# A change to a kernel

A Trainium2 kernel in raw Bass. Each change is traced through the code before it is run; then its result is given, and at the end why.

## The inputs

From the reference program:

~~~python
kernel_name = 'mk_seq_postln_d1_jaxref_r8_73ab13'
~~~

The reference program's inputs, by name, type and shape:

~~~text
L0_attn_x: float32 [2, 1024, 256]
L0_attn_qkv: float32 [256, 768]
L0_attn_o_proj: float32 [256, 256]
L0_attn_gamma: float32 [256]
L0_attn_beta: float32 [256]
L0_ffn_wq: float32 [256, 2048]
L0_ffn_bq: float32 [2048]
L0_ffn_wk: float32 [256, 2048]
L0_ffn_bk: float32 [2048]
L0_ffn_wv: float32 [256, 2048]
L0_ffn_bv: float32 [2048]
L0_ffn_wo: float32 [2048, 256]
L0_ffn_bo: float32 [256]
L0_ffn_ln1_w: float32 [256]
L0_ffn_ln1_b: float32 [256]
L0_ffn_ln2_w: float32 [256]
L0_ffn_ln2_b: float32 [256]
L0_ffn_w_gate: float32 [256, 4]
L0_ffn_we1: float32 [4, 256, 256]
L0_ffn_be1: float32 [4, 256]
L0_ffn_we2: float32 [4, 256, 256]
L0_ffn_be2: float32 [4, 256]
~~~

## The kernel

This version passes the check below. Parts that the changes do not touch are left out, as marked.

~~~python
from contextlib import ExitStack
import numpy as np
import concourse.bass as bass
from concourse import mybir
F32 = mybir.dt.float32
F32R = mybir.dt.float32r
BF16 = mybir.dt.bfloat16
ALU = mybir.AluOpType
ACT = mybir.ActivationFunctionType
AX = mybir.AxisListType
P = 128
BATCH, T, D = 2, 1024, 256
NT = T // P
KD = D // P
HEADS, HD = 16, 128
PAIRS = HEADS // 2
EXPERTS, INNER = 4, 256
EPS = 1e-5
CH = 512
NC = T // CH
TC = CH // P
# ... lines 22 to 24 left out
ROOT_SCALE = float(HD ** -0.25)
# ... lines 26 to 43 left out
VALUES = values_of(LAST) + 1
QK_JC = ((0, 0), (1, 0), (0, 1), (1, 1))
TG = [[i + 1] if i < 4 else [4, i - 3] for i in range(NT)]
LN_VECTORS = (0, 0, 1, 1, 2, 2)
# ... lines 48 to 53 stand in the diff
        self.sem, self.step, self.signalled = sem, step, 0
        self.place = {key: n for n, key in enumerate(order)}
    def at(self, *key):
        return (self.place[key] + 1) * self.step
    def up(self, *key):
        assert self.place[key] == self.signalled, key
        self.signalled += 1
        return self.step
class Steps:
    def __init__(self, sem):
        self.sem, self.n = sem, 0
# ... lines 65 to 67 left out
def build(nc, A):
    with ExitStack() as ctx:
        def sb(name, shape, dt=F32):
            return ctx.enter_context(nc.sbuf_tensor(name, shape, dt))
        def sem(name):
            return ctx.enter_context(nc.semaphore(name))
        def event(name, order, step=1):
            return Event(sem(name), list(order), step)
        spill = nc.dram_tensor("x1_rows", (BATCH, T, D), F32).ap()
        ps_s = ctx.enter_context(nc.psum_tensor("ps_s", [P, 4, CH], F32))
        ps_t = ctx.enter_context(nc.psum_tensor("ps_t", [P, 2, CH], F32))
        ps_m = ctx.enter_context(nc.psum_tensor("ps_m", [P, 2, CH], F32))
        ident = sb("ident", [P, P])
        causal = sb("causal", [P, T], BF16)
        minus_half = sb("minus_half", [P, 2 * TC])
        zero = sb("zero", [P, 1])
        held = sb("held", [P, 1])
        rope = sb("rope", [P, 2, T])
        cos_t, sin_t = rope[:, 0, :], rope[:, 1, :]
        x1_back = rope[:, :, :].rearrange("p a (t d) -> p (a t) d", d=D)
# ... lines 88 to 92 left out
        w_gate = sb("w_gate", [P, KD, EXPERTS])
# ... lines 94 to 102 left out
        acc = sb("acc", [P, BATCH, NT, D])
# ... lines 104 to 111 left out
        prob_s = sb("prob_s", [P, 10 * P])
        prob_b = sb("prob_b", [P, 2, T])
        out_st = prob_b[:, :, :].rearrange("p a (t d) -> p (a t) d", d=D)
# ... lines 115 to 117 left out
        be2 = work[:, 4:6, :].rearrange("p a (e n) -> p (a e) n", n=D)
# ... lines 119 to 135 left out
        var = sb("var", [P, NC, 2, TC])
        recip = sb("recip", [P, NC, TC])
        rstd = sb("rstd", [P, NC, 2, TC])
# ... lines 139 to 153 left out
        comb = sb("comb", [P, BATCH, NT, EXPERTS])
# ... lines 155 to 181 left out
        be2_ld = sem("be2_ld")
# ... lines 183 to 196 left out
        tail_rows_done = sem("tail_rows_done")
        rows_end = event("rows_end", [(*key, t) for key in jobs if key[0] >= END_JOB for t in range(TC)])
# ... lines 199 to 207 left out
        x1_added = event("x1_added", chunks)
# ... lines 209 to 247 left out
        rinv_done = event("rinv_done", [(u, c) for u in range(UNITS) for c in range(NC)])
# ... lines 249 to 258 left out
        gated = event("gated", [(b,) for b in range(BATCH)])
        mid_mm = event("mid_mm", mids)
        gelu_done = event("gelu_done", mids)
        mid_hi_done = event("mid_hi_done", mids)
# ... lines 263 to 270 stand in the diff
        def rows_event(job):
            return rows_dve if job in (0, 1, 4) else rows_act
        def hT_event(job):
# ... lines 274 to 280 left out
        def score_range(i):
            if i < 4:
                return slice(i * CH, i * CH + (i + 1) * P)
            width = (i + 1) * P // 2
            middle = i % 2 * 2 * CH + CH
            return slice(middle - width, middle + width)
        all_scores = ps_s[:, :, :].rearrange("p a n -> p (a n)")
        def probs(i):
            if i < 4:
                first = (0, 1, 3, 6)[i] * P
                return prob_s[:, first:first + (i + 1) * P]
            return prob_b[:, i % 2, 0:(i + 1) * P]
        def transposed(i, j):
            first = 4 * j + (4 if i < 4 else 0)
            return slice(first, first + TG[i][j]), slice(i % 4 * P, (i % 4 + 1) * P)
        def t_bank(u, i, j):
            return ps_t[:, t_mm.place[u, i, j] % 2, :]
        def vec_bank(m):
# ... lines 299 to 304 stand in the diff
            return whole[:, e * CH:(e + 1) * CH]
        def we1_part(n, e, k):
            return flat((qk_hi, qk_lo)[n][:, 0])[:, (2 * e + k) * INNER:(2 * e + k + 1) * INNER]
# ... lines 308 to 326 left out
        def _(pe):
# ... lines 328 to 347 left out
            def product(out, lhs, rhs, first, last):
                for k, (x, y) in enumerate(((0, 0), (0, 1), (1, 0))):
                    ins = pe.matmul(out, lhs[x], rhs[y], start=first and k == 0, stop=last and k == 2)
                return ins
# ... lines 352 to 367 left out
            def fold_product(m):
# ... lines 369 to 373 left out
                for i in range(KD):
                    for d in range(KD):
                        part = slice(d * D + i * P, d * D + (i + 1) * P)
# ... lines 377 to 401 left out
            def project_q(u, x):
# ... lines 403 to 405 left out
                if u < 2:
# ... lines 407 to 410 left out
                    for k in range(KD):
                        if x % 2 == 0 and not u:
                            pe.wait_ge(hT_lo_dve.sem, hT_lo_dve.at(0, c, k))
                        part = slice(j * P, (j + 1) * P)
# ... lines 415 to 467 left out
            def transposes(u, i):
# ... lines 469 to 471 left out
                for j, size in enumerate(TG[i]):
# ... lines 473 to 475 left out
                    for k in range(size):
                        part = slice((4 * j + k) * P, (4 * j + k + 1) * P)
# ... lines 478 to 491 left out
            def outputs(u, c):
# ... lines 493 to 496 left out
                tiles = TC * (c + 1)
# ... lines 498 to 506 left out
            def out_project(u, c, g):
# ... lines 508 to 513 left out
                for t in range(2):
                    tile = slice((2 * g + t) * P, (2 * g + t + 1) * P)
                    last = product(out[:, t * D:(t + 1) * D], (oT_hi[:, tile], oT_lo[:, tile]),
                                   (wo_hi[:, h, :], wo_lo[:, h, :]), True, True)
                last.then_inc(wo_mm.sem, wo_mm.up(u, c, g))
            def bias_row():
                out = take_bank("bob")
                pe.wait_ge(bv_lo_done, 1)
                pe.matmul(out[:, 0:D], ones[:, :], bv_hi[:, :], start=True, stop=False)
                pe.matmul(out[:, 0:D], ones[:, :], bv_lo[:, :], start=False, stop=True).then_inc(bob_mm, 1)
            def gate_logits(b, c):
# ... lines 525 to 528 left out
                for t in range(TC):
                    for k in range(KD):
                        last = pe.matmul(out[:, t * EXPERTS:(t + 1) * EXPERTS], hf[:, k, t * P:(t + 1) * P],
                                         w_gate[:, k, :], start=(k == 0), stop=(k == KD - 1))
                last.then_inc(gate_mm.sem, gate_mm.up(b, c))
            def expert_in(b, u):
                c, e = u // EXPERTS, u % EXPERTS
# ... lines 536 to 539 left out
                for i in range(2):
                    out = take_bank("mid", b, 2 * u + i)
                    part = slice(i * P, (i + 1) * P)
                    for k in range(KD):
                        last = product(out, (we1_part(0, e, k)[:, part], we1_part(1, e, k)[:, part]),
                                       hT(b, k, slice(c * CH, (c + 1) * CH)), k == 0, k == KD - 1)
                    last.then_inc(mid_mm.sem, mid_mm.up(b, 2 * u + i))
            def expert_out(b, u):
                e = u % EXPERTS
                if b == 0 and u < EXPERTS:
                    pe.wait_ge(we_lo.sem, we_lo.at(2, e))
                pe.wait_ge(mid_lo_done.sem, mid_lo_done.at(b, 2 * u + 1))
                for g in range(2):
                    n = 2 * u + g
                    if 16 * b + n >= 4:
                        pe.wait_ge(mixed.sem, 16 * b + n - 3)
                    elif n == 0:
# ... lines 557 to 566 stand in the diff
                fold_weight(1)
                vectors(0)
                warm(0)
                warm(1)
# ... lines 571 to 832 left out
        def _(act):
            def load_weights(m):
                cols = slice(2 * D, 3 * D) if m else slice(0, 2 * D)
                act.dma_start(qkv_st[:, :, cols],
                              A["L0_attn_qkv"].rearrange("(k p) n -> p k n", p=P)[:, :, cols]).then_inc(w_attn_ld[m], 16)
            def load_norm(row, name):
                act.dma_start(norm_st[row:row + 2, :], A[name].rearrange("(r n) -> r n", n=P)).then_inc(norm_ld, 16)
            def double(b, c):
                act.wait_ge(rows_dve.sem, rows_dve.at(b, c, TC - 1))
                x = flat(acc[:, b, tiles_of(c), :])
                act.activation(x, x, ACT.Copy, scale=2.0).then_inc(doubled.sem, doubled.up(b, c))
            def load_proj():
                act.dma_start(op_st, A["L0_attn_o_proj"].rearrange("(k p) n -> p k n", p=P)).then_inc(op_ld, 16)
# ... lines 846 to 851 left out
            def high_fold(m):
                act.wait_ge(fold_mm.sem, fold_mm.at(m))
                dst = (pT_hi[:, 0, :], pT_hi[:, 1, :], pT_hi[:, 2, :], flat(wo_hi[:, :, :]), flat(wv_hi[:, :, :]))[m]
                act.activation(dst, m_bank("fold", m), ACT.Identity,
                               scale=S1_SCALE if m == 0 else 1.0).then_inc(fold_hi.sem, fold_hi.up(m))
            def ln_affine(job, c):
# ... lines 858 to 860 left out
                for k in range(KD):
# ... lines 862 to 869 left out
                    src = m_bank("ln", job, c, k) if job else ps_s[:, KD * c + k, :]
                    act.activation(hf[:, k, :], src, ACT.Identity, bias=ln_b[:, m, k:k + 1],
                                   scale=ln_w[:, m, k:k + 1]).then_inc(ln_f.sem, ln_f.up(job, c, k))
                    if job:
                        act.activation(hT_hi[:, b, k, c * CH:(c + 1) * CH], src, ACT.Identity, bias=ln_b[:, m, k:k + 1],
                                       scale=ln_w[:, m, k:k + 1]).then_inc(hT_hi_act.sem, hT_hi_act.up(job, c, k))
            def ln_rows(job, c):
# ... lines 877 to 881 left out
                for t in range(TC):
                    if job in (2, 3):
                        act.wait_ge(ln_x1.sem, ln_x1.at(job, c, t))
                        ins = act.activation(rows[:, t, :], acc[:, b, TC * c + t, :], ACT.Identity, bias=zero[:, 0:1],
                                             scale=rstd[:, c, 1, t:t + 1])
                    else:
# ... lines 888 to 893 stand in the diff
                    act.wait_ge(stored[c].sem, stored[c].at(0))
                for t in range(TC):
                    ins = act.activation(out_st[:, TC * c + t, :], acc[:, b, TC * c + t, :], ACT.Identity,
                                         bias=nmr[:, c, t:t + 1], scale=rstd[:, c, 0, t:t + 1])
                    ins.then_inc(rows_end.sem, rows_end.up(END_JOB + b, c, t))
# ... lines 899 to 903 left out
            def add_bias(u, x):
# ... lines 905 to 912 left out
                act.activation(qb[:, x % 2, :], m_bank("q", u, x), ACT.Identity,
                               bias=bqk[:, j, head_:head_ + 1]).then_inc(qb_done.sem, qb_done.up(u, x))
# ... lines 915 to 919 left out
            def high_values(s, g):
                act.wait_ge(v_mm.sem, v_mm.at(s, g))
                act.activation(flat(v_hi[:, s % 2, 2 * g:2 * g + 2, :]), m_bank("v", s, g),
                               ACT.Copy).then_inc(v_hi_done.sem, v_hi_done.up(s, g))
            def high_qk_weights(p, h):
# ... lines 925 to 927 left out
                act.activation(wqk_hi[:, h].rearrange("p j k n -> p (j k n)"), wst[:, 0, :], ACT.Copy,
                               scale=ROOT_SCALE).then_inc(wqk_hi_done.sem, wqk_hi_done.up(p, h))
            def high_v_weights(p):
                act.wait_ge(wv_ld.sem, wv_ld.at(p))
                act.wait_ge(v_mm.sem, v_mm.at(2 * p + 1, 3))
                act.activation(flat(wv_hi[:, :, :]), wst[:, 1, :],
# ... lines 934 to 971 left out
            def gelu_mid(b, n):
# ... lines 973 to 977 left out
                act.activation(gelu[:, n % 2, :], m_bank("mid", b, n), ACT.Gelu,
                               bias=be1[:, n // 2 % EXPERTS, n % 2:n % 2 + 1]).then_inc(gelu_done.sem, gelu_done.up(b, n))
            def high_mid(b, n):
                u = n // 2
                act.wait_ge(gelu_done.sem, gelu_done.at(b, n))
                if 8 * b + u >= 2:
                    act.wait_ge(out_mm.sem, 16 * b + 2 * (u - 1))
# ... lines 985 to 1171 left out
            def ends():
# ... lines 1173 to 1263 left out
                gate_exps(1, 1)
                middle(0, 7)
                middle(1, 0)
# ... lines 1267 to 1272 stand in the diff
                middle(1, 6)
                end_rows(0, 1)
                middle(1, 7)
# ... lines 1276 to 1281 left out
        def _(dve):
            def link(ins, links):
                ins.then_inc(links.sem, 1)
                dve.wait_ge(links.sem, links.next())
            def low_fold(m):
                dve.wait_ge(fold_hi.sem, fold_hi.at(m))
                hi = (pT_hi[:, 0, :], pT_hi[:, 1, :], pT_hi[:, 2, :], flat(wo_hi[:, :, :]), flat(wv_hi[:, :, :]))[m]
                lo = (pT_lo[:, 0, :], pT_lo[:, 1, :], pT_lo[:, 2, :], flat(wo_lo[:, :, :]), flat(wv_lo[:, :, :]))[m]
                dve.scalar_tensor_tensor(lo, m_bank("fold", m), S1_SCALE if m == 0 else 1.0, hi.bitcast(F32), ALU.mult,
                                         ALU.subtract).then_inc(fold_lo.sem, fold_lo.up(m))
            def copy_vectors(m):
# ... lines 1293 to 1297 left out
                else:
                    dve.tensor_scalar(flat(bqk[:, :, :]), src[:, n - 2 * HEADS:n], ROOT_SCALE, None, ALU.mult)
                    dve.tensor_copy(vec[:, NORM_ROWS:VEC_ROWS], src[:, 0:n]).then_inc(vec_done, 1)
            def ln_stats(job, c):
                b = job % 2
                for t in range(TC):
                    if t % 2 == 0:
# ... lines 1305 to 1308 left out
                        elif job < END_JOB:
                            dve.wait_ge(bob_added.sem, bob_added.at(b, c))
                        else:
                            dve.wait_ge(mixed.sem, mixed.at(b, 8 * c + 6 + t // 2))
                    last = dve.bn_stats(stats[:, c, t, :], acc[:, b, TC * c + t, :])
                link(last, ln_links)
                dve.tensor_copy(held[:, 0:1], zero[:, 0:1])
# ... lines 1316 to 1318 left out
                last = dve.tensor_scalar(var[:, c, 0, :], mv[:, c, :, 1], EPS, None, ALU.add)
                if job in (2, 3):
                    link(last, ln_links)
                    link(dve.reciprocal(recip[:, c, :], var[:, c, 0, :]), ln_links)
                    link(dve.tensor_tensor(recip[:, c, :], recip[:, c, :], mv[:, c, :, 1], ALU.mult), ln_links)
# ... lines 1324 to 1331 stand in the diff
                dve.tensor_copy(held[:, 0:1], zero[:, 0:1])
# ... lines 1333 to 1344 stand in the diff
            def ln_apply(job, c):
                b = job % 2
                dve.wait_ge(ln_rstd.sem, ln_rstd.at(job, c))
                if job in (2, 3):
                    for t in range(TC):
                        rows_ = acc[:, b, TC * c + t, :]
                        dve.tensor_scalar(rows_, rows_, mv[:, c, t, 0:1], rstd[:, c, 0, t:t + 1], ALU.subtract,
                                          ALU.mult).then_inc(ln_x1.sem, ln_x1.up(job, c, t))
                elif job >= 5:
                    dve.scalar_tensor_tensor(nmr[:, c, :], mv[:, c, :, 0], -1.0, rstd[:, c, 0, :], ALU.mult,
                                             ALU.mult).then_inc(ln_nmr.sem, ln_nmr.up(job, c))
                else:
# ... lines 1357 to 1359 left out
                    for t in range(TC):
                        dve.tensor_scalar(rows[:, t, :], acc[:, b, TC * c + t, :], mv[:, c, t, 0:1], rstd[:, c, 0, t:t + 1],
                                          ALU.subtract, ALU.mult).then_inc(rows_dve.sem, rows_dve.up(job, c, t))
            def split_first(c):
                cols = slice(c * CH, (c + 1) * CH)
# ... lines 1365 to 1370 left out
            def low_first(u, x):
                j, c = QK_JC[x]
                cols = slice(c * CH, (c + 1) * CH)
# ... lines 1374 to 1376 left out
            def rotate(u, x):
# ... lines 1378 to 1385 left out
                dve.scalar_tensor_tensor(qc[:, ring3(u, x), :], m_bank("q", u, x), bqk[:, j, head_:head_ + 1],
                                         cos_t[:, c * CH:(c + 1) * CH], ALU.add,
                                         ALU.mult).then_inc(cos_done.sem, cos_done.up(u, x))
            def low_values(s, g):
                dve.wait_ge(v_hi_done.sem, v_hi_done.at(s, g))
                part = (slice(None), s % 2, slice(2 * g, 2 * g + 2), slice(None))
# ... lines 1392 to 1399 left out
            def add_value_bias(p, h):
                dve.wait_ge(wo_ld.sem, wo_ld.at(p, h))
                scale = bv[:, 2 * p + h:2 * p + h + 1]
                if (p, h) == (0, 0):
                    dve.wait_ge(vec_done, 2)
                    ins = dve.tensor_scalar(bv_sum[:, :], wo_st[:, :], scale, None, ALU.mult)
                else:
                    n = bv_added.place[p, h]
                    dve.wait_ge(bv_added.sem, n)
                    ins = dve.scalar_tensor_tensor(bv_sum[:, :], wo_st[:, :], scale, bv_sum[:, :], ALU.mult, ALU.add)
                ins.then_inc(bv_added.sem, bv_added.up(p, h))
            def add_bias_row():
                dve.wait_ge(bob_mm, 1)
                dve.wait_ge(bo_ld, 16)
                dve.tensor_tensor(bob[:, 0, :], m_bank("bob")[:, 0:D], bo[:, :], ALU.add).then_inc(bob_done, 1)
# ... lines 1415 to 1430 left out
            def invert(u, c):
                dve.wait_ge(exp_done.sem, exp_done.at(u, TC * c + TC - 1))
                dve.reciprocal(rinv[:, u % 2, tiles_of(c)], rsum[:, u % 2, tiles_of(c)]).then_inc(
                    rinv_done.sem, rinv_done.up(u, c))
            def accumulate(u, c, g):
# ... lines 1436 to 1451 left out
                for t in range(2):
                    tile = TC * c + 2 * g + t
                    last = dve.scalar_tensor_tensor(acc[:, b, tile, :], src[:, t * D:(t + 1) * D],
                                                    rinv[:, u % 2, tile:tile + 1], acc[:, b, tile, :], ALU.mult, ALU.add)
                last.then_inc(acc_done.sem, acc_done.up(u, c, g))
            def gate_copy(b, c):
                dve.wait_ge(gate_mm.sem, gate_mm.at(b, c))
                dve.tensor_copy(logit[:, tiles_of(c), :], m_bank("gate", b, c)[:, 0:TC * EXPERTS].rearrange(
                    "p (t e) -> p t e", e=EXPERTS)).then_inc(gate_got.sem, gate_got.up(b, c))
            def gating_1(b):
                wide = [P, NT, EXPERTS]
# ... lines 1463 to 1466 left out
            def gating_2(b):
                wide = [P, NT, EXPERTS]
                dve.wait_ge(gate_exp.sem, gate_exp.at(b, 0))
                link(dve.tensor_reduce(g2[:, :, :], prob4[:, :, :], AX.X, ALU.add), gate_links)
                link(dve.reciprocal(g3[:, :, :], g2[:, :, :]), gate_links)
                link(dve.tensor_tensor(prob4[:, :, :], prob4[:, :, :], g3[:, :, :].to_broadcast(wide), ALU.mult), gate_links)
                for a in range(EXPERTS):
                    if a:
                        last = dve.tensor_tensor(beats[:, :, 0:a, a], prob4[:, :, a:a + 1].to_broadcast([P, NT, a]),
                                                 prob4[:, :, 0:a], ALU.is_gt)
                    if a + 1 < EXPERTS:
                        last = dve.tensor_tensor(beats[:, :, a + 1:, a],
                                                 prob4[:, :, a:a + 1].to_broadcast([P, NT, EXPERTS - 1 - a]),
                                                 prob4[:, :, a + 1:], ALU.is_ge)
                link(last, gate_links)
                link(dve.tensor_reduce(rank[:, :, :], beats[:, :, :, :], AX.X, ALU.add), gate_links)
                dve.tensor_scalar(is1[:, :, :], rank[:, :, :], 0.0, None, ALU.is_equal)
                link(dve.tensor_scalar(is2[:, :, :], rank[:, :, :], 1.0, None, ALU.is_equal), gate_links)
                link(dve.tensor_tensor(rank[:, :, :], prob4[:, :, :], is2[:, :, :], ALU.mult), gate_links)
                dve.tensor_reduce(g4[:, :, :], rank[:, :, :], AX.X, ALU.add)
# ... lines 1487 to 1489 left out
            def gating_3(b):
                wide = [P, NT, EXPERTS]
                dve.wait_ge(gate_exp.sem, gate_exp.at(b, 1))
                link(dve.tensor_scalar(g2[:, :, :], e21[:, :, :], 1.0, None, ALU.add), gate_links)
                link(dve.reciprocal(g3[:, :, :], g2[:, :, :]), gate_links)
                dve.tensor_tensor(is1[:, :, :], is1[:, :, :], g3[:, :, :].to_broadcast(wide), ALU.mult)
# ... lines 1496 to 1516 stand in the diff
                    link(dve.tensor_tensor(halves, halves, be2[:, e:e + 1, :].to_broadcast([P, 2, D]), ALU.add), mix_links)
# ... lines 1518 to 1523 stand in the diff
                    tile = TC * c + 2 * g + t
                    last = dve.scalar_tensor_tensor(acc[:, b, tile, :], bank[:, t * D:(t + 1) * D],
                                                    comb[:, b, tile, e:e + 1], acc[:, b, tile, :], ALU.mult, ALU.add)
                last.then_inc(mixed.sem, mixed.up(b, n))
# ... lines 1528 to 1699 left out
            def ends():
# ... lines 1701 to 1795 left out
                mix(0, 1, 0)
                mix(0, 1, 1)
                gate_copy(1, 0)
                ln_apply(5, 1)
                mix(0, 2, 0)
                gate_copy(1, 1)
                mix(0, 2, 1)
                gating_1(1)
                mix(0, 3, 0)
                mix(0, 3, 1)
                gating_2(1)
                mix(0, 4, 0)
                mix(0, 4, 1)
                ln_stats(6, 0)
                mix(0, 5, 0)
                mix(0, 5, 1)
                mix(0, 6, 0)
                mix(0, 6, 1)
                gating_3(1)
                mix(0, 7, 0)
                ln_apply(6, 0)
                mix(0, 7, 1)
                mix(1, 0, 0)
                mix(1, 0, 1)
                ln_stats(6, 1)
                mix(1, 1, 0)
                mix(1, 1, 1)
                mix(1, 2, 0)
                mix(1, 2, 1)
                ln_apply(6, 1)
                mix(1, 3, 0)
                mix(1, 3, 1)
                mix(1, 4, 0)
                mix(1, 4, 1)
                ln_stats(7, 0)
                ln_apply(7, 0)
                mix(1, 5, 0)
# ... lines 1833 to 1845 stand in the diff
            ends()
        @block.gpsimd
        def _(pool):
            pool.memset(ident[:, :], 0.0)
            pool.memset(zero[:, :], 0.0)
            pool.memset(prob_s[:, 0:P], 0.0)
            pool.memset(causal[:, :], 0.0)
            pool.memset(minus_half[:, :], -0.5).then_inc(const_done, 1)
# ... lines 1854 to 1856 left out
            pool.affine_select(out=prob_s[:, 0:P], in_=prob_s[:, 0:P], compare_op=ALU.is_ge, fill=MASKED,
                               base=0, pattern=[[-1, P]], channel_multiplier=1).then_inc(const_done, 1)
            pool.wait_ge(const_done, 2)
            pool.tensor_copy(causal[:, T - P:T], prob_s[:, 0:P])
            pool.memset(ones[:, :].bitcast(F32), 1.0)
            pool.memset(beats[:, :, :, :], 0.0).then_inc(const_done, 1)
            def ln_power(job, c):
                pool.wait_ge(ln_var.sem, ln_var.at(job, c))
                if 1 <= job <= END_JOB:
                    ready = rows_event(job - 1)
                    pool.wait_ge(ready.sem, ready.at(job - 1, c, TC - 1))
                elif job > END_JOB:
                    pool.wait_ge(rows_end.sem, rows_end.at(job - 1, c, TC - 1))
                n = 2 if job in (2, 3) else 1
                pool.tensor_tensor(flat(rstd[:, c, 0:n, :]), flat(var[:, c, 0:n, :]), minus_half[:, 0:n * TC],
                                   ALU.pow).then_inc(ln_rstd.sem, ln_rstd.up(job, c))
            def tail_power(g):
# ... lines 1874 to 1881 stand in the diff
                for k in range(KD):
                    pool.wait_ge(hT_hi_act.sem, hT_hi_act.at(job, c, k))
                    pool.tensor_tensor(hT_lo[:, b, k, cols], hf[:, k, :], hT_hi[:, b, k, cols].bitcast(F32),
                                       ALU.subtract).then_inc(hT_lo_pool.sem, hT_lo_pool.up(job, c, k))
            def low_v_weights(p):
                pool.wait_ge(wv_hi_done.sem, wv_hi_done.at(p))
                pool.tensor_tensor(flat(wv_lo[:, :, :]), wst[:, 1, :], flat(wv_hi[:, :, :]).bitcast(F32),
# ... lines 1889 to 1893 left out
            def turn(u, x):
# ... lines 1895 to 1898 left out
                pool.tensor_tensor(qs[:, x % 2, :], qs[:, x % 2, :], sin_t[:, c * CH:(c + 1) * CH],
                                   ALU.mult).then_inc(sin_done.sem, sin_done.up(u, x))
                pool.wait_ge(sin_done.sem, sin_done.at(u, x))
                pool.wait_ge(cos_done.sem, cos_done.at(u, x))
                pool.tensor_tensor(qc[:, ring3(u, x), :], qc[:, ring3(u, x), :], qs[:, x % 2, :],
                                   ALU.add).then_inc(rope_done.sem, rope_done.up(u, x))
            def low_qk(u, x):
                j, c = QK_JC[x]
                cols = slice(c * CH, (c + 1) * CH)
# ... lines 1908 to 1914 left out
            def add_row(b, c):
# ... lines 1916 to 1918 left out
                x = acc[:, b, tiles_of(c), :]
                pool.tensor_tensor(x, x, bob[:, :, :].to_broadcast([P, TC, D]),
                                   ALU.add).then_inc(bob_added.sem, bob_added.up(b, c))
            def add_x1(b, c):
                ready = rows_event(4 + b)
                pool.wait_ge(ready.sem, ready.at(4 + b, c, TC - 1))
                pool.wait_ge(x1_ld.sem, x1_ld.at(b))
# ... lines 1926 to 1931 stand in the diff
                pool.tensor_tensor(mid_part(1, u, n % 2), gelu[:, n % 2, :], mid_part(0, u, n % 2).bitcast(F32),
                                   ALU.subtract).then_inc(mid_lo_done.sem, mid_lo_done.up(b, n))
            def low_proj():
# ... lines 1935 to 1991 left out
            def ends():
# ... lines 1993 to 2051 left out
                low_mid(1, 2)
                low_mid(1, 3)
                low_mid(1, 4)
                low_mid(1, 5)
# ... lines 2056 to 2061 stand in the diff
                low_mid(1, 10)
                low_mid(1, 11)
                low_mid(1, 12)
                ln_power(7, 0)
                low_mid(1, 13)
                low_mid(1, 14)
# ... lines 2068 to 2073 stand in the diff
            ends()
        @block.sync
        def _(sp):
            def x_rows(b, c):
                return A["L0_attn_x"][b].rearrange("(t p) d -> p t d", p=P)[:, tiles_of(c), :]
            def load_x(b, c):
                for g in range(2):
                    part = slice(TC * c + 2 * g, TC * c + 2 * g + 2)
                    sp.dma_start(acc[:, b, part, :], x_rows(b, c)[:, 2 * g:2 * g + 2, :]).then_inc(x_ld[b, c, g], 16)
            def load_norm(row, name):
                sp.dma_start(norm_st[row:row + 2, :], A[name].rearrange("(r n) -> r n", n=P)).then_inc(norm_ld, 16)
            def load_bias(row, name):
                sp.dma_start(bias_st[row:row + HEADS, :], A[name].rearrange("(r n) -> r n", n=P)).then_inc(bias_ld, 16)
            def load_rest():
                sp.wait_ge(w_attn_ld[1], 16)
            def load_be1():
                sp.dma_start(bias_st[0:2 * EXPERTS, :], A["L0_ffn_be1"].rearrange("e (i p) -> (e i) p", p=P)).then_inc(bias_ld, 16)
            def load_rope():
                for dst, src in ((cos_t, A["rope_cos"]), (sin_t, A["rope_sin"])):
                    sp.dma_start(dst, src).then_inc(rope_ld, 16)
            def load_qk_weights(p, h):
                cols = slice((2 * p + h) * HD, (2 * p + h + 1) * HD)
                if (p, h) != (0, 0):
                    sp.wait_ge(wqk_lo_done.sem, wqk_lo_done.place[p, h])
                for j, name in enumerate(("wq", "wk")):
                    sp.dma_start(wqk_st[:, j], A["L0_ffn_" + name][:, cols].rearrange("(k p) n -> p k n", p=P)).then_inc(wqk_ld.sem, 16)
                wqk_ld.up(p, h)
            def load_v_weights(p):
                cols = slice(2 * p * HD, 2 * (p + 1) * HD)
                if p:
                    sp.wait_ge(wv_lo_done.sem, p)
                sp.dma_start(wv_st, A["L0_ffn_wv"][:, cols].rearrange("(k p) n -> p k n", p=P)).then_inc(wv_ld.sem, wv_ld.up(p))
            def load_o_weights(p, h):
                n = wo_ld.place[p, h]
                if n:
                    sp.wait_ge(wo_lo_done.sem, n)
                    sp.wait_ge(bv_added.sem, n)
                sp.dma_start(wo_st[:, :], A["L0_ffn_wo"][(2 * p + h) * HD:(2 * p + h + 1) * HD, :]).then_inc(wo_ld.sem, wo_ld.up(p, h))
            def swap(u, x):
                sp.wait_ge(qb_done.sem, qb_done.at(u, x))
                before = q_before(u, x, 2)
                if before:
                    sp.wait_ge(rope_done.sem, rope_done.at(*before))
                half = HD // 2
                sp.dma_start(qs[0:half, x % 2, :], qb[half:HD, x % 2, :]).then_inc(swap_of(u, x).sem, 16)
                sp.dma_start(qs[half:HD, x % 2, :], qb[0:half, x % 2, :]).then_inc(swap_of(u, x).sem, 16)
                swap_of(u, x).up(u, x)
            def dram_rows(x, b, c):
                return x[b].rearrange("(t p) d -> p t d", p=P)[:, tiles_of(c), :]
            def keep_x1(b, c):
                sp.wait_ge(ln_x1.sem, ln_x1.at(2 + b, c, TC - 1))
                sp.dma_start(dram_rows(spill, b, c), acc[:, b, tiles_of(c), :]).then_inc(spilled[b, c], 16)
            def load_x1(b):
                for c in range(NC):
                    sp.wait_ge(spilled[b, c], 16)
                if b == 0:
                    sp.wait_ge(rope_done.sem, rope_done.at(LAST, 3))
                else:
                    sp.wait_ge(x1_added.sem, x1_added.at(0, 1))
                sp.dma_start(x1_back, spill[b].rearrange("(t p) d -> p t d", p=P)).then_inc(x1_ld.sem, x1_ld.up(b))
            def load_expert(m, e):
                n = we_hi.place[m, e]
                if n >= 2:
                    sp.wait_ge(we_lo.sem, n - 1)
                else:
                    sp.wait_ge(wqk_lo_done.sem, wqk_lo_done.at(PAIRS - 1, 1))
                    sp.wait_ge(wv_lo_done.sem, wv_lo_done.at(PAIRS - 1))
                src = A["L0_ffn_we1" if m == 1 else "L0_ffn_we2"][e].rearrange("(k p) n -> p k n", p=P)
                sp.dma_start(wst[:, e % 2, :].rearrange("p (k n) -> p k n", k=KD), src).then_inc(we_ld[e % 2].sem, we_ld[e % 2].up(m, e))
            def load_be2():
                sp.wait_ge(qk_lo_done.sem, qk_lo_done.at(LAST, 3))
# ... lines 2145 to 2160 stand in the diff
                    sp.dma_start(w_gate[:, k, :], A["L0_ffn_w_gate"][k * P:(k + 1) * P, :]).then_inc(moe_ld, 16)
            def start():
                load_x(0, 0)
                load_norm(6, 'L0_attn_beta')
# ... lines 2165 to 2208 left out
            def ends():
# ... lines 2210 to 2224 left out
                load_expert(1, 2)
                load_expert(1, 3)
                load_x1(0)
                load_x1(1)
# ... lines 2229 to 2235 stand in the diff
                head(u)
            ends()
_INS = ["L0_attn_x", "L0_attn_qkv", "L0_attn_o_proj", "L0_attn_gamma", "L0_attn_beta", "L0_ffn_wq", "L0_ffn_bq",
        "L0_ffn_wk", "L0_ffn_bk", "L0_ffn_wv", "L0_ffn_bv", "L0_ffn_wo", "L0_ffn_bo", "L0_ffn_ln1_w", "L0_ffn_ln1_b",
        "L0_ffn_ln2_w", "L0_ffn_ln2_b", "L0_ffn_w_gate", "L0_ffn_we1", "L0_ffn_be1", "L0_ffn_we2", "L0_ffn_be2"]
def _rope_tables():
    inv = (np.float32(1.0) / np.float32(THETA) ** (np.arange(0, HD, 2, dtype=np.float32) / np.float32(HD))).astype(np.float32)
    angle = np.concatenate([inv, inv])[:, None] * np.arange(T, dtype=np.float32)[None, :]
    sign = np.where(np.arange(HD) < HD // 2, -1.0, 1.0).astype(np.float32)[:, None]
    return np.cos(angle).astype(np.float32), (np.sin(angle) * sign).astype(np.float32)
def kernel(**inputs):
# ... lines 2247 to 2255 left out
    dram["out"] = nc.dram_tensor("out_rows", (BATCH, T, D), F32, kind="ExternalOutput").ap()
# ... lines 2257 to 2259 left out
~~~

## The check

Each version is built for the chip and then run in the instruction-level simulator with its race detector on. The run must end, and the outputs must be finite and agree with the reference within bounds. A version can fail by a data race, a semaphore race, a deadlock, NaN or inf, wrong values, a read of memory that it has not written, or a refusal by the build. The simulator fills memory that was never written with NaN and refuses most reads of bytes that still belong to an earlier tile.

## Change 1, to the kernel above

~~~diff
--- before.py
+++ after.py
@@ -48,6 +48,7 @@
 LN_JOBS = 6
 END_JOB = 6
 LAST_EXPERT = (BATCH - 1, NC * EXPERTS - 1)
+TAIL = ((0, 1), (2,), (3,))
 VEC_ROWS, NORM_ROWS = 68, 12
 class Event:
     def __init__(self, sem, order, step=1):
@@ -263,8 +264,12 @@
         mid_lo_done = event("mid_lo_done", mids)
         out_mm = event("out_mm", mids)
         mixed = event("mixed", mids)
-        bias2 = sem("bias2")
+        bias_scaled = sem("bias_scaled")
+        bias_added = sem("bias_added")
+        tile_mm = sem("tile_mm")
+        tile_mixed = sem("tile_mixed")
         mix_links = Steps(sem("mix_links"))
+        tail_stored = sem("tail_stored")
         stored = [event(f"stored_{c}", [(b,) for b in range(BATCH)], 32) for c in range(NC)]
         def flat(x):
             return x.rearrange("p a n -> p (a n)")
@@ -299,6 +304,8 @@
             return ps_t[:, 1, m * P:(m + 1) * P]
         def tiles_of(c):
             return slice(TC * c, TC * (c + 1))
+        scaled = prob_s[:, 0:T]
+        last_tile = ps_t[:, 0, 0:D]
         def we_dst(m, e, n):
             x = ((qk_hi, qk_lo), (v_hi, v_lo))[m - 1][n]
             whole = x[:, 0].rearrange("p a n -> p (a n)")
@@ -557,10 +564,15 @@
                         pe.wait_ge(exp_done.sem, exp_done.at(LAST, NT - 1))
                     for t in range(2):
                         tile = slice((2 * g + t) * P, (2 * g + t + 1) * P)
+                        out = ps_s[:, n % 4, t * D:(t + 1) * D]
+                        if (b, u) == LAST_EXPERT and (g, t) == (1, 1):
+                            out = last_tile
                         for i in range(2):
-                            last = product(ps_s[:, n % 4, t * D:(t + 1) * D],
+                            last = product(out,
                                            (mid_part(0, u, i)[:, tile], mid_part(1, u, i)[:, tile]),
                                            (we2_part(0, e, i), we2_part(1, e, i)), i == 0, i == 1)
+                        if (b, u) == LAST_EXPERT and (g, t) == (1, 0):
+                            last.then_inc(tile_mm, 1)
                     last.then_inc(out_mm.sem, out_mm.up(b, n))
             def start():
                 fold_weight(0)
@@ -888,6 +900,14 @@
                         ins = act.activation(rows[:, t, :], acc[:, b, TC * c + t, :], ACT.Identity,
                                              bias=nmr[:, c, t:t + 1], scale=rstd[:, c, 0, t:t + 1])
                     ins.then_inc(rows_act.sem, rows_act.up(job, c, t))
+            def scale_bias():
+                b, e = LAST_EXPERT[0], EXPERTS - 1
+                act.wait_ge(be2_ld, 16)
+                act.wait_ge(gated.sem, gated.at(b))
+                for t in range(TC):
+                    ins = act.activation(scaled[:, t * D:(t + 1) * D], be2[:, e, :], ACT.Identity, bias=zero[:, 0:1],
+                                         scale=comb[:, b, TC + t, e:e + 1])
+                ins.then_inc(bias_scaled, 1)
             def end_rows(b, c):
                 act.wait_ge(ln_nmr.sem, ln_nmr.at(END_JOB + b, c))
                 if b:
@@ -1267,6 +1287,7 @@
                 middle(1, 1)
                 middle(1, 2)
                 middle(1, 3)
+                scale_bias()
                 end_rows(0, 0)
                 middle(1, 4)
                 middle(1, 5)
@@ -1324,8 +1345,11 @@
                     last = dve.tensor_scalar(var[:, c, 1, :], recip[:, c, :], EPS, None, ALU.add)
                 last.then_inc(ln_var.sem, ln_var.up(job, c))
             def tail_stats(g):
-                tiles = (2 * g, 2 * g + 1)
-                dve.wait_ge(mixed.sem, mixed.at(1, 14 + g))
+                tiles = TAIL[g]
+                if g == 1:
+                    dve.wait_ge(tile_mixed, 1)
+                else:
+                    dve.wait_ge(mixed.sem, mixed.at(1, 14 if g == 0 else 15))
                 for t in tiles:
                     last = dve.bn_stats(stats[:, 1, t, :], acc[:, 1, TC + t, :])
                 link(last, ln_links)
@@ -1333,12 +1357,13 @@
                 for t in tiles:
                     last = dve.bn_aggr(mv[:, 1, t, :], stats[:, 1, t, :])
                 link(last, ln_links)
-                part = slice(2 * g, 2 * g + 2)
+                part = slice(tiles[0], tiles[-1] + 1)
                 dve.tensor_scalar(var[:, 1, 0, part], mv[:, 1, part, 1], EPS, None, ALU.add).then_inc(tail_var, 1)
             def tail_rows(g):
                 dve.wait_ge(tail_rstd, g + 1)
-                dve.wait_ge(stored[1].sem, stored[1].at(0))
-                for t in (2 * g, 2 * g + 1):
+                if g == 0:
+                    dve.wait_ge(stored[1].sem, stored[1].at(0))
+                for t in TAIL[g]:
                     last = dve.tensor_scalar(out_st[:, TC + t, :], acc[:, 1, TC + t, :], mv[:, 1, t, 0:1],
                                              rstd[:, 1, 0, t:t + 1], ALU.subtract, ALU.mult)
                 last.then_inc(tail_rows_done, 1)
@@ -1496,21 +1521,27 @@
                 link(dve.tensor_tensor(g4[:, :, :], e21[:, :, :], g3[:, :, :], ALU.mult), gate_links)
                 link(dve.tensor_tensor(is2[:, :, :], is2[:, :, :], g4[:, :, :].to_broadcast(wide), ALU.mult), gate_links)
                 dve.tensor_tensor(comb[:, b, :, :], is1[:, :, :], is2[:, :, :], ALU.add).then_inc(gated.sem, gated.up(b))
-            def mix_bias(b, u):
-                c, e = u // EXPERTS, u % EXPERTS
-                dve.wait_ge(mixed.sem, mixed.at(b, 2 * u - 1))
-                for t in range(TC):
-                    tile = TC * c + t
-                    last = dve.scalar_tensor_tensor(acc[:, b, tile, :], be2[:, e, :], comb[:, b, tile, e:e + 1],
-                                                    acc[:, b, tile, :], ALU.mult, ALU.add)
-                last.then_inc(bias2, 1)
+            def mix_tile(t):
+                b, (c, e) = LAST_EXPERT[0], (NC - 1, EXPERTS - 1)
+                if t == 2:
+                    dve.wait_ge(tile_mm, 1)
+                    dve.wait_ge(mixed.sem, mixed.at(b, 13))
+                    out = ps_s[:, 3, 0:D]
+                else:
+                    dve.wait_ge(out_mm.sem, out_mm.at(b, 15))
+                    out = last_tile
+                tile = TC * c + t
+                ins = dve.scalar_tensor_tensor(acc[:, b, tile, :], out,
+                                               comb[:, b, tile, e:e + 1], acc[:, b, tile, :], ALU.mult, ALU.add)
+                if t == 2:
+                    ins.then_inc(tile_mixed, 1)
+                else:
+                    ins.then_inc(mixed.sem, mixed.up(b, 15))
             def mix(b, u, g):
                 c, e, n = u // EXPERTS, u % EXPERTS, 2 * u + g
                 bank = ps_s[:, n % 4, :]
                 dve.wait_ge(out_mm.sem, out_mm.at(b, n))
-                if (b, u) == LAST_EXPERT:
-                    dve.wait_ge(bias2, 1)
-                else:
+                if (b, u) != LAST_EXPERT:
                     if n == 0 and b == 0:
                         dve.wait_ge(be2_ld, 16)
                     halves = bank.rearrange("p (t d) -> p t d", d=D)
@@ -1518,6 +1549,8 @@
                 if e == 0:
                     dve.wait_ge(gated.sem, gated.at(b))
                     dve.wait_ge(x1_added.sem, x1_added.at(b, c))
+                    if c and b:
+                        dve.wait_ge(bias_added, 1)
                 else:
                     dve.wait_ge(mixed.sem, mixed.at(b, n - 2))
                 for t in range(2):
@@ -1833,13 +1866,15 @@
                 mix(1, 5, 1)
                 mix(1, 6, 0)
                 mix(1, 6, 1)
-                mix_bias(1, 7)
                 mix(1, 7, 0)
                 tail_stats(0)
-                mix(1, 7, 1)
+                mix_tile(2)
                 tail_stats(1)
+                mix_tile(3)
+                tail_stats(2)
                 tail_rows(0)
                 tail_rows(1)
+                tail_rows(2)
             start()
             for u in range(3, LAST - 2):
                 head(u)
@@ -1874,8 +1909,8 @@
                 pool.wait_ge(tail_var, g + 1)
                 if g == 0:
                     pool.wait_ge(rows_end.sem, rows_end.at(END_JOB, 1, TC - 1))
-                part = slice(2 * g, 2 * g + 2)
-                pool.tensor_tensor(rstd[:, 1, 0, part], var[:, 1, 0, part], minus_half[:, 0:2],
+                part = slice(TAIL[g][0], TAIL[g][-1] + 1)
+                pool.tensor_tensor(rstd[:, 1, 0, part], var[:, 1, 0, part], minus_half[:, 0:len(TAIL[g])],
                                    ALU.pow).then_inc(tail_rstd, 1)
             def ln_low(job, c):
                 b, cols = job % 2, slice(c * CH, (c + 1) * CH)
@@ -1926,6 +1961,12 @@
                 x = flat(acc[:, b, tiles_of(c), :])
                 pool.tensor_tensor(x, x, flat(x1_back[:, tiles_of(c), :]),
                                    ALU.add).then_inc(x1_added.sem, x1_added.up(b, c))
+            def add_scaled():
+                b, c = LAST_EXPERT[0], NC - 1
+                pool.wait_ge(bias_scaled, 1)
+                pool.wait_ge(x1_added.sem, x1_added.at(b, c))
+                x = flat(acc[:, b, tiles_of(c), :])
+                pool.tensor_tensor(x, x, scaled, ALU.add).then_inc(bias_added, 1)
             def low_mid(b, n):
                 pool.wait_ge(mid_hi_done.sem, mid_hi_done.at(b, n))
                 u = n // 2
@@ -2056,6 +2097,7 @@
                 low_mid(1, 6)
                 low_mid(1, 7)
                 add_x1(1, 1)
+                add_scaled()
                 low_mid(1, 8)
                 ln_power(6, 1)
                 low_mid(1, 9)
@@ -2068,6 +2110,7 @@
                 low_mid(1, 15)
                 tail_power(0)
                 tail_power(1)
+                tail_power(2)
             start()
             for u in range(3, LAST - 2):
                 head(u)
@@ -2145,16 +2188,21 @@
                 sp.dma_start(flat(be2), A["L0_ffn_be2"].rearrange("e n -> (e n)").partition_broadcast(P)).then_inc(be2_ld, 16)
             def store(b, c):
                 for g in range(2):
-                    if (b, c) == (1, 1):
-                        sp.wait_ge(tail_rows_done, g + 1)
-                    else:
-                        sp.wait_ge(rows_end.sem, rows_end.at(END_JOB + b, c, 2 * g + 1))
+                    sp.wait_ge(rows_end.sem, rows_end.at(END_JOB + b, c, 2 * g + 1))
                     sp.dma_start(dram_rows(A["out"], b, c)[:, 2 * g:2 * g + 2, :],
                                  out_st[:, TC * c + 2 * g:TC * c + 2 * g + 2, :]).then_inc(stored[c].sem, 16)
                 stored[c].up(b)
+            def store_tail():
+                b, c = LAST_EXPERT[0], NC - 1
+                for g, tiles in enumerate(TAIL):
+                    sp.wait_ge(tail_rows_done, g + 1)
+                    part = slice(tiles[0], tiles[-1] + 1)
+                    sp.dma_start(dram_rows(A["out"], b, c)[:, part, :],
+                                 out_st[:, TC * c + tiles[0]:TC * c + tiles[-1] + 1, :]).then_inc(tail_stored, 16)
             def finish():
-                for c in range(NC):
-                    sp.wait_ge(stored[c].sem, stored[c].at(1))
+                sp.wait_ge(stored[0].sem, stored[0].at(1))
+                sp.wait_ge(stored[1].sem, stored[1].at(0))
+                sp.wait_ge(tail_stored, 16 * len(TAIL))
             def load_vectors():
                 sp.dma_start(bo[:, :], A["L0_ffn_bo"].partition_broadcast(P)).then_inc(bo_ld, 16)
                 for k in range(KD):
@@ -2229,7 +2277,7 @@
                 store(0, 0)
                 store(1, 0)
                 store(0, 1)
-                store(1, 1)
+                store_tail()
                 finish()
             start()
             for u in range(3, LAST - 2):
~~~

### Trace

1. Hunks, in order.
- `TAIL = ((0, 1), (2,), (3,))`.
- `bias2` becomes `bias_scaled` and `bias_added`; `tile_mm`, `tile_mixed` and `tail_stored` are new.
- `scaled` aliases `prob_s[:, 0:T]`; `last_tile` aliases `ps_t[:, 0, 0:D]`.
- `expert_out`: the last tile of (1,7) goes to `last_tile`, and the tile before it signals `tile_mm`.
- ACT: `scale_bias`, called after `middle(1, 3)`.
- DVE: `tail_stats`/`tail_rows` follow TAIL; `mix_bias` goes, `mix_tile` comes; `mix` waits `bias_added`; the end sequence is reordered.
- Pool: `tail_power` follows TAIL; `add_scaled` is new; a third power is called.
- SP: `store` loses its (1,1) case; `store_tail` is new and `finish` waits differently.

2. Space and shapes. No tensor is added. `prob_s` is 10*128 = 1280 wide and `scaled` takes 1024 = TC*D = 4*256, so it is in bounds. `last_tile` is 256 fp32 = 1 KiB inside one bank. `flat(acc[:, 1, 4:8, :])` is [128,1024], equal to `scaled`. Five semaphores are added and one is removed; the total stands partly in omitted lines.

3. Is `scaled` free when ACT writes it? Attention probabilities for i < 4 use `prob_s`: ACT writes them and PE transposes read them. `scale_bias` follows `middle(1, 3)`, whose `gelu_mid` consumes bank "mid" (1,6) and (1,7), produced by PE with `mid_mm`. The expert matmuls of batch 1 come after the last attention unit on PE (`expert_out` even waits `exp_done.at(LAST, NT - 1)`), and the Trainium skill's TensorE page states that matmuls start and complete in program order. The transposes are therefore over. Whether another view of `prob_s` exists, beyond Pool's `prob_s[:, 0:P]` at the start, lies in omitted lines.

4. Are the sources of `scale_bias` ready? `be2[:, 3, :]` is guarded by `act.wait_ge(be2_ld, 16)`, a full DMA count. `comb[:, 1, 4+t, 3:4]` is written by DVE before `gated.up(b)`, and ACT waits `gated.at(1)`. `zero` is an old constant. The four writes cover columns 0..255 up to 768..1023; the increment rides on the last ACTIVATE, and that queue is in order.

5. Could the `gated` wait cycle? `gating_3(1)` stands on DVE before `mix(0, 7, 0)`. For `middle(1, 3)`, u = 3 gives `high_mid` a wait of `out_mm` >= 16 + 4 = 20, so PE has done (1,0..3). n = 3 needs `mixed` >= 16+3-3 = 16, which is all of batch 0's mixes. Thus `gated` for batch 1 is already up. No cycle.

6. Could Pool block? `add_scaled` sits after `add_x1(1, 1)` and before `low_mid(1, 8)`. It needs `bias_scaled`, which needs only ACT past `middle(1, 3)`. Those ACT steps n = 6, 7 need at most earlier `low_mid` calls; all up to (1,7) precede `add_scaled`. DVE's `mix(1, 4, *)` waits `bias_added`; PE's `expert_out` n = 8 is not needed by ACT before that point, because `scale_bias` precedes `middle(1, 4)`. `x1_added.at(1, 1)` was just signalled by the preceding call. Closed.

7. Race on `acc` batch 1, tiles 4..7? `add_x1` writes, then Pool waits its own semaphore before the second add, which matters even though both share partitions. DVE first touches these tiles afterwards in `mix(1, 4, 0)`, with c = 1, b = 1, e = 0: it waits both `x1_added` and `bias_added`. For `mix(1, 5, *)` onward the `mixed` chain carries it. Batch 0 never enters `if c and b`, as its bias remains in `halves`.

8. Is the bias still counted once? (1,7) means c = 1, e = 3. `scaled` holds be2[3]*comb[1, 4+t, 3], added once to tiles 4..7. `(b, u) != LAST_EXPERT` skips the bank addition for `mix(1, 7, 0)`, and `mix_tile` adds none. All other experts take the bank path. Values agree.

9. PSUM for the last group. n = 15 waits `mixed` >= 28, so n = 11, the former user of bank 3, is finished. t = 0 writes `ps_s[:, 3, 0:256]`, then signals `tile_mm` on its sixth matmul (2 i × 3 products). t = 1 writes `ps_t` bank 0, so DVE reading bank 3 in `mix_tile(2)` meets no PE write in that bank. Is `ps_t` bank 0 idle? Printed readers evacuate attention transposes, and PE consumed those copies in `outputs` of the last unit long before. `start` clears only that bank's bits, where no group is open. `m_bank`'s body is omitted; printed names give `ps_m` as a separate tensor.

10. `mix_tile` dependencies. For t = 2 it waits `tile_mm` 1 and `mixed.at(1, 13)` = 30, the write of tiles 6 and 7 in `mix(1, 6, 1)`. For t = 3 only `out_mm.at(1, 15)` is waited, but the same DVE stream already passed 30, so tile 7 is visible. `mixed.up` runs 14 then 15, meeting `place` order. The removed `mix_bias` wait on 13 is thus covered for tiles 6, 7; `mix(1, 7, 0)` waits `mixed.at(1, 12)` for tiles 4, 5.

11. Tail. `tail_stats(0)` waits `mixed` 31 for tiles 4, 5; g = 1 waits `tile_mixed` for tile 6; g = 2 waits `mixed` 32 for tile 7. Parts are 0:2, 2:3, 3:4, disjoint in `var`, `mv`, `rstd`. Links follow `bn_stats` and `bn_aggr`. `tail_power` waits 1, 2, 3, with all increments from DVE in order; its first also waits ACT's `rows_end` before overwriting `rstd`. The old `var` reader, `ln_power(6, 1)`, finished before `ln_apply(6, 1)` passed. `tail_rows` waits `tail_rstd` 1, 2, 3, and `minus_half` slices are 2, 1, 1 of 8 columns. No read outruns its write.

12. Stores. `stored[1]` receives 2*16 = 32 from `store(0, 1)`; `tail_rows(0)` waits `at(0)` = 32 before writing `out_st` tiles 4..7, and later calls on DVE inherit that. `store_tail` waits `tail_rows_done` 1, 2, 3 and issues three DMAs with slices matching. They share `tail_stored`, where the DMA page warns that an intermediate value says nothing about which landed; the sole wait is for 48, the complete total. `finish` also takes `stored[0].at(1)` = 64 for both batches of c = 0.

13. Weighing. The riskiest new access is ACT's reuse of `prob_s`, closed by the `mid_mm` wait inside `middle(1, 3)` and PE's program order; next is `last_tile`, closed by PE's earlier consumption of the transposes. The remaining doubt is a hidden alias of `prob_s` or another user of `ps_t`. The forecast is a pass.

Verdict before the run: it passes the check (chance of passing: 84 in 100).

### Result

The version passed the check.

## Why change 1 passed

A near version failed with a data race:

~~~text
PsumBankConflict: PSUM bank conflict (core 0): DVE READ(ps_s) and the earlier PE WRITE(ps_s) both use PSUM bank 3, partitions 0-31, and nothing orders them: the earlier instruction is PE instruction #7109 and engine DVE is only synchronized with PE instructions through #7103.
Prior Instruction I-9076 :  PE Matmult out=[dt.float32@ps_s_set+1792:[[2048, 128], [1, 256]]] in=[dt.float32r@v_hi_set+1792:[[4096, 128], [1, 256]], dt.float32r@qk_lo_set+2944:[[4096, 128], [1, 128]]] start_tensor_calc=False stop_tensor_calc=True tile_size=(128, 128) tile_position=(0, 0)  update:S[out_mm]++1
[cut]
~~~

From that version to this one:

~~~diff
--- before.py
+++ after.py
@@ -306,4 +306,5 @@
             return slice(TC * c, TC * (c + 1))
         scaled = prob_s[:, 0:T]
+        last_tile = ps_t[:, 0, 0:D]
         def we_dst(m, e, n):
             x = ((qk_hi, qk_lo), (v_hi, v_lo))[m - 1][n]
@@ -564,6 +565,9 @@
                     for t in range(2):
                         tile = slice((2 * g + t) * P, (2 * g + t + 1) * P)
+                        out = ps_s[:, n % 4, t * D:(t + 1) * D]
+                        if (b, u) == LAST_EXPERT and (g, t) == (1, 1):
+                            out = last_tile
                         for i in range(2):
-                            last = product(ps_s[:, n % 4, t * D:(t + 1) * D],
+                            last = product(out,
                                            (mid_part(0, u, i)[:, tile], mid_part(1, u, i)[:, tile]),
                                            (we2_part(0, e, i), we2_part(1, e, i)), i == 0, i == 1)
@@ -1523,8 +1527,10 @@
                     dve.wait_ge(tile_mm, 1)
                     dve.wait_ge(mixed.sem, mixed.at(b, 13))
+                    out = ps_s[:, 3, 0:D]
                 else:
                     dve.wait_ge(out_mm.sem, out_mm.at(b, 15))
+                    out = last_tile
                 tile = TC * c + t
-                ins = dve.scalar_tensor_tensor(acc[:, b, tile, :], ps_s[:, 3, (t - 2) * D:(t - 1) * D],
+                ins = dve.scalar_tensor_tensor(acc[:, b, tile, :], out,
                                                comb[:, b, tile, e:e + 1], acc[:, b, tile, :], ALU.mult, ALU.add)
                 if t == 2:
~~~

The weakest place is the early read: `mix_tile(2)` starts after `tile_mm`, while PE still has the six matmuls (2 `i` × 3 products) of tile 3 to run. What keeps it right is `out = last_tile`. It sends tile 3 to `ps_t[:, 0, 0:D]`, so no PE write is left in bank 3 when DVE reads `ps_s[:, 3, 0:D]`. `mix_tile(3)` waits `out_mm.at(b, 15)`, the end of those matmuls.

The near version wrote tile 3 to the second half of bank 3. Its message names PE #7109, output offset 1792 = 3*512 + 256, carrying `out_mm`, with DVE synchronized only through #7103. The gap of six is tile 3's product count, so #7103 is likely the matmul that raises `tile_mm`. The DVE instruction is not identified in the part of the message shown; it is likely `mix_tile(2)`, since `mix_tile(3)` waits for `out_mm`, which #7109 raises.

The bytes differ, yet the message counts a conflict by bank and partitions. The Trainium skill's PSUM page agrees: two engines on one bank and quadrant collide, even at disjoint columns. There it is a hardware error on trn2, with wrong reads; a chip run of either version is not run.

`ps_t` bank 0 should be idle by then: its attention transposes come earlier, and their copies feed attention outputs on which the last expert's input depends. The lines that read the bank are left out, so the evidence for this is the pass.

The trace in hindsight. The forecast was right. Step 9 decided it: it set `mix_tile(2)` on bank 3 against PE's remaining write and found that write in `ps_t` bank 0. Every step's conclusion holds, but step 9's "Printed readers evacuate attention transposes" is not true of the printed code: `t_bank` is defined there, and no line that reads it is printed. Recounted: 28 = 16 + 15 - 3, 30 for `mixed.at(1, 13)`, 20 for `out_mm`, 48 for `tail_stored`, six matmuls per tile. Steps 3, 5 and 6 rest on `middle`, whose body is left out. Step 9 rests on `m_bank` and on the transposes' evacuation, also left out. The pass settles, for the simulator only, the doubts about a hidden alias of `prob_s` and another user of `ps_t`.

To carry over. When a change lets an engine read a finished part of what a run of matmuls writes before the run ends, check that the matmuls still to run write another PSUM bank (or quadrant), not merely other columns, or that they are ordered after that read.
